# A change to a kernel

A Trainium2 kernel in raw Bass. Each change is traced through the code before it is run; then its result is given, and at the end why.

## The inputs

From the reference program:

~~~python
kernel_name = 'mk_perceiver_d1_seqx_r4_0f7a23'
~~~

The reference program's inputs, by name, type and shape:

~~~text
x: float32 [8, 64, 256]
ctx_1024: float32 [8, 1601, 256]
mask_BxSxS2_bf0: bool [8, 64, 1601]
L0_xattn_Wq: float32 [256, 256]
L0_xattn_bq: float32 [256]
L0_xattn_Wk: float32 [256, 256]
L0_xattn_bk: float32 [256]
L0_xattn_Wv: float32 [256, 256]
L0_xattn_bv: float32 [256]
L0_xattn_Wo: float32 [256, 256]
L0_xattn_bo: float32 [256]
L0_attn_Wq: float32 [16, 16, 256]
L0_attn_bq: float32 [16, 16]
L0_attn_Wk: float32 [16, 16, 256]
L0_attn_bk: float32 [16, 16]
L0_attn_Wv: float32 [16, 16, 256]
L0_attn_bv: float32 [16, 16]
L0_attn_Wo: float32 [256, 256]
L0_attn_bo: float32 [256]
L0_ffn_W_r: float32 [256, 256]
L0_ffn_W_k: float32 [256, 256]
L0_ffn_W_v: float32 [256, 256]
L0_ffn_mu_r: float32 [256]
L0_ffn_mu_k: float32 [256]
~~~

## The kernel

This version passes the check below. Parts that the changes do not touch are left out, as marked.

~~~python
import concourse.bass as bass
from concourse import mybir
from contextlib import ExitStack
F32 = mybir.dt.float32
F32R = mybir.dt.float32r
BF16 = mybir.dt.bfloat16
I32 = mybir.dt.int32
U8 = mybir.dt.uint8
ALU = mybir.AluOpType
ACT = mybir.ActivationFunctionType
AX = mybir.AxisListType
P = 128
C_ID, C_PAIR, C_HEAD, C_SIDE = 0, 128, 160, 168
CONSTS = 176
class Ring:
    def __init__(self, banks, filled, freed, per_batch=0):
        self.banks, self.filled, self.freed = banks, filled, freed
        self.n, self.turns = len(banks), per_batch // len(banks)
    def bank(self, u):
        return self.banks[u % self.n]
    def count(self, u, batch):
        return batch * self.turns + u // self.n if self.turns else u // self.n
    def wait_free(self, eng, u, batch=0):
        if u >= self.n:
            eng.wait_ge(self.freed[u % self.n], self.count(u, batch))
    def wait_filled(self, eng, u, batch=0):
        eng.wait_ge(self.filled[u % self.n], self.count(u, batch) + 1)
    def last_fills(self, us):
        last = {}
        for u in us:
            last[u % self.n] = u
        return [(n, u // self.n + 1) for n, u in last.items()]
    def wait_taken(self, eng, us, batch=0):
        for n, count in self.last_fills(us):
            eng.wait_ge(self.freed[n], batch * self.turns + count if self.turns else count)
# ... lines 36 to 38 left out
):
    B, LQ, D = x.shape
    LK = ctx.shape[1]
    H = 16
    DK = D // H
    DH = D // P
    G = H // 2
    PAIR = 2 * DK
    KT = -(-LK // P)
    KTAIL = LK - (KT - 1) * P
    KPAD = KT * P
    CH = 402
    NCH = 4
    KS = NCH * CH
    T = B * LQ
    TJ = T // P
    LAST = B - 1
    QSCALE = -1.0 / DK ** 0.5
    MASKED = 2.0 ** 60
    PADDED = 2.0 ** 100
    EPS = 1e-5
    RSQRT_SEED = 0x5F3759DF
    assert T % P == 0 and KS >= LK and CH % 2 == 0 and 2 * LQ == P
    PT_TILES = [range(0, 2), range(2, 6), range(6, 10), range(10, 13)]
    LAST_PT = len(PT_TILES) - 1
    NV = NC = (KT + 1) // 2
    NK = DH * NCH
    NW = 7
    def turns_of(*turns):
        return [[(item.rstrip("0123456789"), int(item.lstrip("PVCKWYXQ"))) for item in turn.split()] for turn in turns]
    WORK = turns_of(
        "P0 P1 P2 P3 V0 V1 V2",
        "P0 P1 P2 P3 V3 V4 C0 C1",
        "P0 P1 P2 P3 V5 C2 V6 C3",
        "P0 P1 P2 P3 C4 C5 C6",
        "P0 P1 P2 P3 K0 K1 K2",
        "P0 P1 P2 P3 K3 K4 K5",
        "P0 P1 P2 P3 K6",
        "P0 P1 P2 P3 K7",
    )
    WORK_LAST = turns_of(
        "P0 P1 P2 P3 V0 V1 V2",
        "P0 P1 P2 P3 V3 V4 V5",
        "P0 P1 P2 P3 V6 W0 W1",
        "P0 P1 P2 P3 Y0 Y1 Y2 W2",
        "P0 P1 P2 P3 W3 W4 W5",
        "P0 P1 P2 P3 W6 X0 X1",
        "P0 P1 P2 P3 X2 QK0",
        "P0 P1 P2 P3 QK1 QK2",
    )
    EARLY = TJ - 1
    def uses(work):
        order = [("P", g, n) if kind == "P" else (kind, n) for g in range(G) for kind, n in work[g]]
        return {item: n for n, item in enumerate(order)}
    USE, USE_LAST = uses(WORK), uses(WORK_LAST)
    PER = len(USE)
    PIECES = [range(0, 4), range(4, 8), range(8, 12), range(12, KT)]
    XQ = {item: n for n, item in enumerate([("X", 0), ("X", 1), ("Q", 0), ("Q", 1)])}
    FIRST = [("C", n) for n in range(NC)] + [("K", n) for n in range(NK)]
    FUSE = {item: n for n, item in enumerate(FIRST)}
    BASE = len(FIRST)
    STAGES = ["Y", "X", "QK", "V", "S0", "S1", "T0", "T1", "O", "OT", "Y2", "X3", "F", "FV"]
    SKEW = [0, 1, 2, 3]
    TAIL = sorted(((n, j) for n in range(len(STAGES)) for j in range(TJ) if j >= EARLY or n >= 3),
                  key=lambda nj: (nj[0] + SKEW[nj[1]], nj[1]))
    TAIL = [(STAGES[n], j) for n, j in TAIL]
    TUSE = {item: n for n, item in enumerate(TAIL)}
    with ExitStack() as stack:
        def sb(name, shape, dt):
            return stack.enter_context(nc.sbuf_tensor(name, shape, dt))
        def sem(name):
            return stack.enter_context(nc.semaphore(name))
        context = sb("context", [P, KT, D], F32)
        ctxT_hi = sb("ctxT_hi", [P, DH, KPAD], F32R)
        ctxT_lo = sb("ctxT_lo", [P, DH, KPAD], F32R)
        keysT = sb("keysT", [P, 2, DH, KS], F32)
        k_stack = sb("k_stack", [3 * PAIR, G, KS], F32R)
        q_stack = sb("q_stack", [3 * PAIR, G, P], F32R)
        probs = sb("probs", [P, 2, KPAD], F32)
        probsT = sb("probsT", [P, 4, KT, P], F32)
        values = sb("values", [P, KT, D], F32)
        mask_b = sb("mask_b", [P, LK], U8)
        mask_add = sb("mask_add", [P, KS], BF16)
        wk_hi = sb("wk_hi", [P, DH, D], F32R)
        wk_lo = sb("wk_lo", [P, DH, D], F32R)
        wv_hi = sb("wv_hi", [P, DH, D], F32R)
        wv_lo = sb("wv_lo", [P, DH, D], F32R)
        wo = sb("wo", [P, DH, D], F32)
        attnT = sb("attnT", [P, DH, T], F32)
        xres = sb("xres", [P, TJ, D], F32)
        cst = sb("cst", [P, CONSTS], F32)
        cols = sb("cols", [P, 2, DH], F32)
        q_scale = sb("q_scale", [P, 2], F32)
        q_bias = sb("q_bias", [P, DH, 2], F32)
        bv_row = sb("bv_row", [P, 2, D], F32)
        bo_row = sb("bo_row", [P, D], F32)
        xmin = sb("xmin", [P, 2], F32)
        psums = sb("psums", [P, G], F32)
        precip = sb("precip", [P, 4], F32)
        pair_recip = sb("pair_recip", [P, 4, PAIR], F32)
        recipT = sb("recipT", [P, P], F32)
        prod = sb("prod", [P, 2, LQ], F32)
        stats = sb("stats", [P, TJ, 6], F32)
# ... lines 142 to 144 left out
        newton_bits = sb("newton_bits", [P, 1, TJ], I32)
        sbv_col = sb("sbv_col", [P, 3, DH], F32)
        sbo_row = sb("sbo_row", [P, D], F32)
        mus = sb("mus", [P, 2, 2, DH], F32)
# ... lines 149 to 156 left out
        flat_k = keysT[:, :, :, :].rearrange("p a b c -> p (a b c)")
        def part(flat, at, *shape):
            size = 1
            for s in shape:
                size *= s
            v = flat[:, at:at + size]
            if len(shape) == 2:
                return v.rearrange("p (a b) -> p a b", b=shape[1])
            if len(shape) == 3:
                return v.rearrange("p (a b c) -> p a b c", b=shape[1], c=shape[2])
            return v.rearrange("p (a b c d) -> p a b c d", b=shape[1], c=shape[2], d=shape[3])
# ... lines 168 to 173 left out
        Q_LO_TILE = 4608 // (KT * P)
        score_banks = stack.enter_context(nc.psum_tensor("score_banks", [P, NCH, 512], F32))
        ring_banks = [stack.enter_context(nc.psum_tensor(f"ring{n}", [P, 512], F32)) for n in range(3)]
        pv_bank = stack.enter_context(nc.psum_tensor("pv_bank", [P, 512], F32))
        q_dram = nc.dram_tensor("q_pairs", (2, B, DH, P, P), F32, kind="Internal").ap()
# ... lines 179 to 215 left out
        ring = Ring(ring_banks, [sem(f"filled{n}") for n in range(3)], [sem(f"freed{n}") for n in range(3)], PER)
        xq = Ring([score_banks[:, n, :] for n in range(NCH)], [sem(f"xq_filled{n}") for n in range(4)], [sem(f"xq_freed{n}") for n in range(4)])
        tail_banks = [score_banks[:, n, :] for n in range(NCH)] + [r[:, :] for r in ring_banks] + [pv_bank[:, :]]
        tring = Ring(tail_banks, [sem(f"tfilled{n}") for n in range(8)], [sem(f"tfreed{n}") for n in range(8)])
        assert PER % 3 == 0
        def use(item, last=False):
            return BASE + (USE_LAST if last else USE)[item]
# ... lines 223 to 225 left out
        def wT(n):
            return wT6[:, n] if n < 6 else wT1
        W_Q, W_K, W_V, W_O, W_FR, W_FK, W_FV = range(NW)
        HH = H // DH
        VW = DK + 1
        at_k = NW * DH * D
        xn2 = part(flat_k, at_k, TJ, D)
        xnT2 = part(flat_k, at_k + TJ * D, TJ, DH, P)
        q2T = part(flat_k, 0, TJ, DH, P)
        k2T = part(flat_k, TJ * D, TJ, DH, P)
        xrT = part(flat_k, 2 * TJ * D, TJ, DH, P)
        xkT = part(flat_p, TJ * 2 * D, TJ, DH, P)
# ... lines 238 to 248 left out
        xn3_ready = sem("xn3_ready")
# ... lines 250 to 253 left out
        def wait_qk(eng, j):
            if j < EARLY:
                ring.wait_taken(eng, [use(("QK", j), True)], LAST)
            else:
                tring.wait_taken(eng, [TUSE["QK", j]])
        max2 = sb("max2", [P, TJ, DH, HH], F32)
        recip2 = sb("recip2", [P, TJ, H], F32)
        def load_context(eng, b):
            src = ctx[b] if type(b) is int else \
                ctx.rearrange("b s d -> (b s d)")[bass.ds(b, LK * D)].rearrange("(s d) -> s d", d=D)
            eng.dma_start(context[:, 0:KT - 1, :],
                          src[0:(KT - 1) * P, :].rearrange("(t p) d -> p t d", p=P)).then_inc(context_loaded, 16)
            eng.dma_start(context[0:KTAIL, KT - 1, :], src[(KT - 1) * P:LK, :]).then_inc(context_loaded, 16)
        def stackings(g, b):
            return (b + 1) * 48 + (48 if g == 1 else 0)
        SMALL = 16 * 10
        PADS = 3
        block = stack.enter_context(nc.Block())
        @block.sync
        def _(sp):
            sp.dma_start(xres[:, :, :], x.rearrange("(j b) q d -> (b q) j d", b=2)).then_inc(x_loaded, 16)
            sp.dma_start(cst[:, :], consts).then_inc(x_loaded, 16)
            def load_mask(b):
                for h2 in range(2):
                    src = mask[b] if type(b) is int else \
                        mask.rearrange("b q s -> (b q s)")[bass.ds(b, LQ * LK)].rearrange("(q s) -> q s", s=LK)
                    sp.dma_start(mask_b[h2 * LQ:(h2 + 1) * LQ, :], src).then_inc(mask_loaded, 16)
            def load_q(b, second, pairs=range(4), loaded=None):
                for n, which in enumerate((0, 1, 0)):
                    src = q_dram[which, b, second] if type(b) is int else \
                        q_dram.rearrange("w b h r c -> (w b h r c)")[bass.ds(b + (which * B * DH + second) * P * P, P * P)]\
                        .rearrange("(r c) -> r c", c=P)
                    g = second * 4 + pairs[0]
                    sp.dma_start(q_stack[n * PAIR:(n + 1) * PAIR, g:g + len(pairs), :].bitcast(F32),
                                 src.rearrange("(p r) c -> r p c", p=4)[:, pairs[0]:pairs[-1] + 1])\
                      .then_inc(loaded or (q_second_loaded if second else q_first_loaded), 16)
            def stack_keys(half, pairs=range(4)):
                for p in pairs:
                    g = 4 * half + p
                    for n, which in enumerate((0, 0, 1)):
                        sp.dma_start(k_stack[n * PAIR:(n + 1) * PAIR, g, :].bitcast(F32),
                                     keysT[p * PAIR:(p + 1) * PAIR, which, half, :])\
                          .then_inc(stacked[g], 16)
            def load_piece(n):
                tiles = PIECES[n]
                full = min(tiles[-1] + 1, KT - 1)
                if full > tiles[0]:
                    sp.dma_start(context[:, tiles[0]:full, :],
                                 ctx[0, tiles[0] * P:full * P, :].rearrange("(t p) d -> p t d", p=P)).then_inc(piece_loaded[n], 16)
                if full <= tiles[-1]:
                    sp.dma_start(context[0:KTAIL, KT - 1, :], ctx[0, (KT - 1) * P:LK, :]).then_inc(piece_loaded[n], 16)
            def load_w(n, w):
                sp.dma_start(w_raw[:, n], w.rearrange("(t p) n -> p t n", p=P)).then_inc(w_loaded[n], 16)
# ... lines 307 to 335 left out
            def body(b, more):
                def known(v):
                    return v if type(v) is int else sp.snap(v)
                in_loop = type(b) is not int
                mask_at = known((b + 1) * (LQ * LK) if in_loop else b + 1)
                q_at = known((b + 1) * (DH * P * P) if in_loop else b + 1)
                context_at = known((b + 2) * (LK * D) if in_loop else b + 2)
                made = known(b + 1)
                half_scored, scored = known(b * G + G // 2), known(b * G + G)
                turns = known(b * ring.turns)
                transposed = known(turns + (use(("C", NC - 1)) // 3 + 1))
                projected = [[(n, known(turns + c)) for n, c in ring.last_fills([use(("K", half * NCH + n)) for n in range(NCH)])]
                             for half in range(DH)]
                sp.wait_ge(mask_ready, made)
                sp.nop(nofuse=True)
                load_mask(mask_at)
                sp.wait_ge(scores_ready, half_scored)
                sp.nop(nofuse=True)
                load_q(q_at, 0)
                if more:
                    sp.wait_ge(ring.filled[use(("C", NC - 1)) % 3], transposed)
                    sp.nop(nofuse=True)
                    load_context(sp, context_at)
                for n, count in projected[0]:
                    sp.wait_ge(ring.freed[n], count)
                    sp.nop(nofuse=True)
                stack_keys(0)
                sp.wait_ge(scores_ready, scored)
                sp.nop(nofuse=True)
                load_q(q_at, 1)
                for n, count in projected[1]:
                    sp.wait_ge(ring.freed[n], count)
                    sp.nop(nofuse=True)
                stack_keys(1)
# ... lines 370 to 383 left out
        def _(pool):
            for n, v in enumerate((bq, bk)):
                pool.dma_start(cols[:, n, :], v.rearrange("(t p) -> p t", p=P),
                               allow_slow_non_contiguous=True).then_inc(bias_loaded, 16)
# ... lines 388 to 394 left out
            pool.dma_start(wo[:, :, :], Wo.rearrange("(t p) n -> p t n", p=P)).then_inc(small_loaded, 16)
            for n, v in enumerate((sbq, sbk, sbv)):
                pool.dma_start(sbv_col[:, n, :], v.rearrange("h d -> (h d)").rearrange("(t p) -> p t", p=P),
                               allow_slow_non_contiguous=True)\
                    .then_inc(small_loaded, 16)
            pool.dma_start(sbo_row[:, :], sbo.rearrange("(a n) -> a n", a=1).broadcast_to([P, D]))\
                .then_inc(small_loaded, 16)
            for n, v in enumerate((mu_r, mu_k)):
                pool.dma_start(mus[:, n, 0, :], v.rearrange("(t p) -> p t", p=P),
                               allow_slow_non_contiguous=True).then_inc(small_loaded, 16)
            pool.wait_ge(w_hi_ready, 2)
            nc.gpsimd.tensor_tensor(wv_lo[:, :, :], w_raw[:, 2], wv_hi[:, :, :], ALU.subtract).then_inc(wv_ready, 1)
            for which, (src, ready, count) in enumerate(((q_pair_hi, q_hi_ready, 2), (q_pair_lo, q_lo_ready, 3))):
                pool.wait_ge(ready, count)
                for half in range(DH):
# ... lines 410 to 413 left out
            for j in range(TJ):
                nc.gpsimd.tensor_tensor(xres[:, j, :], xres[:, j, :], bo_row[:, :], ALU.add).then_inc(bo_added, 1)
            def add_bias(j):
                pool.wait_ge(xn2_ready, j + 1)
                nc.gpsimd.tensor_tensor(xres[:, j, :], xres[:, j, :], sbo_row[:, :], ALU.add).then_inc(bias_added, 1)
            for j in range(EARLY):
                add_bias(j)
            pool.wait_ge(pv_free, 2 * B + 1)
            for j in range(TJ):
                wait_qk(pool, j)
                if j >= 2:
                    tring.wait_filled(pool, TUSE["S1", j - 2])
                for b2 in range(2):
                    nc.gpsimd.tensor_tensor(
                        k2_diag[:, (j % 2) * 4 + 2 + b2],
                        k2T[:, j, 1, b2 * LQ:(b2 + 1) * LQ].unsqueeze(1).broadcast_to([P, HH, LQ]),
                        head_mask.unsqueeze(2).broadcast_to([P, HH, LQ]), ALU.mult).then_inc(diag_ready[1], 1)
                if j == 1:
                    add_bias(TJ - 1)
        @block.scalar
        def _(act):
            def copy(dst, src):
                return nc.scalar.activation(dst, src, ACT.Copy)
            def context_hi(n, u, b):
                tiles = min(2, KT - 2 * n)
                width = P * tiles if n < NC - 1 else KTAIL
                ring.wait_filled(act, u, b)
                src = ring.bank(u)[:, :].rearrange("p (t k) -> p t k", t=DH)[:, :, 0:width]
                copy(ctxT_hi[:, :, 2 * n * P:2 * n * P + width], src).then_inc(hi_ready, 1)
            def keys_hi(n, u, b, first=False):
                half, c = divmod(n, NCH)
                ring.wait_filled(act, u, b)
                if c == 0 and not first:
                    for g in range(4 * half, 4 * half + 4):
                        act.wait_ge(stacked[g], stackings(g, b))
                nc.scalar.activation(keysT[:, 0, half, c * CH:(c + 1) * CH].bitcast(F32R), ring.bank(u)[:, 0:CH],
                                     ACT.Identity, bias=cols[:, 1, half:half + 1]).then_inc(hi_ready, 1)
            def exps(b, g):
                s = b * G + g
                act.wait_ge(masked_ready, s + 1)
                nc.scalar.activation(probs[:, g % 2, 0:KS], probs[:, g % 2, 0:KS], ACT.Exp,
                                     bias=xmin[:, g % 2:g % 2 + 1], scale=-1.0,
                                     accum_out=psums[:, g:g + 1]).then_inc(probs_ready, 1)
            def take_qk(j, bank, freed):
                for n, dst in enumerate((q2T, k2T)):
                    for half in range(DH):
                        at = (n * DH + half) * P
                        last = nc.scalar.activation(dst[:, j, half], bank[:, at:at + P], ACT.Identity,
                                                    bias=sbv_col[:, n, half:half + 1])
                last.then_inc(freed, 1)
            for n in range(NC):
                context_hi(n, FUSE["C", n], 0)
                if n == 2:
                    for half in range(DH):
                        xq.wait_filled(act, XQ["X", half])
                        copy(xnT[:, half, :], xq.bank(XQ["X", half])).then_inc(xq.freed[XQ["X", half]], 1)
                if n == 3:
                    for i, hi in ((1, wk_hi), (2, wv_hi)):
                        act.wait_ge(w_loaded[i], 16)
                        copy(hi[:, :, :], w_raw[:, i]).then_inc(w_hi_ready, 1)
                if n == NC - 1:
                    act.wait_ge(q_scale_ready, 1)
                    for half in range(DH):
                        xq.wait_filled(act, XQ["Q", half])
                        for h2 in range(2):
                            last = nc.scalar.activation(
                                q_pair[:, half, :, h2, :], xq.bank(XQ["Q", half]).rearrange("p (b q) -> p b q", q=LQ),
                                ACT.Identity, bias=q_bias[:, half, h2:h2 + 1], scale=q_scale[:, h2:h2 + 1])
                        last.then_inc(xq.freed[XQ["Q", half]], 1)
            xq.wait_taken(act, [XQ["Q", half] for half in range(DH)])
            for lo, hi in ((0, 1), (1, B)):
                copy(q_pair_hi[:, :, lo:hi].rearrange("p t b a q -> p t (b a q)").bitcast(F32R),
                     q_pair[:, :, lo:hi].rearrange("p t b a q -> p t (b a q)")).then_inc(q_hi_ready, 1)
                for n in range(NK) if lo == 0 else ():
                    keys_hi(n, FUSE["K", n], 0, first=True)
            exps(0, 0)
            def body(b, last):
                for g in range(G):
                    if g == Q_LO_TILE:
                        act.wait_ge(q_lo_stored, 32)
                    for kind, n in (WORK_LAST if last else WORK)[g]:
                        u = use(("P", g, n) if kind == "P" else (kind, n), last)
                        if kind == "P":
                            ring.wait_filled(act, u, b)
                            bank, tiles = ring.bank(u), PT_TILES[n]
                            done = copy(probsT[:, g % 4, tiles[0]:tiles[-1] + 1, :],
                                        bank[:, 0:len(tiles) * P].rearrange("p (t c) -> p t c", c=P))
                            if g % 4 == 3 and n == LAST_PT:
                                done = copy(recipT[:, :], bank[:, 3 * P:4 * P])
                            done.then_inc(ring.freed[u % 3], 1)
                        if kind == "P" and n == LAST_PT and g < G - 1:
                            exps(b, g + 1)
                        elif kind == "P" and n == LAST_PT and not last:
                            exps(b + 1, 0)
                        if kind == "C":
                            context_hi(n, u, b)
                        if kind == "W":
                            ring.wait_filled(act, u, b)
                            copy(wT(n)[:, :, :], ring.bank(u)[:, :].rearrange("p (t d) -> p t d", t=DH))\
                                .then_inc(ring.freed[u % 3], 1)
                        if kind == "K":
                            keys_hi(n, u, b)
                        if kind == "X":
                            ring.wait_filled(act, u, b)
                            nc.scalar.activation(xnT2[:, n].rearrange("p t c -> p (t c)"), ring.bank(u)[:, 0:D], ACT.Copy)\
                                .then_inc(ring.freed[u % 3], 1)
                        if kind == "QK":
                            ring.wait_filled(act, u, b)
                            take_qk(n, ring.bank(u), ring.freed[u % 3])
            with act.Fori(0, LAST) as b:
                body(b, False)
            body(LAST, True)
            act.wait_ge(pv_free, 2 * B + 1)
            for stage, j in TAIL:
                u = TUSE[stage, j]
                if stage in ("Y", "O", "Y2", "FV"):
                    continue
                tring.wait_filled(act, u)
                bank, freed = tring.bank(u), tring.freed[u % tring.n]
                if stage == "X":
                    copy(xnT2[:, j].rearrange("p t c -> p (t c)"), bank[:, 0:D]).then_inc(freed, 1)
                elif stage == "QK":
                    take_qk(j, bank, freed)
                elif stage == "V":
                    for h2 in range(2):
                        last = nc.scalar.activation(
                            v2[:, 2 * j:2 * j + 2, :, h2 * VW:h2 * VW + DK].rearrange("p b g d -> p (b g) d"),
                            bank[:, :].rearrange("p (a h d) -> p a h d", h=2, d=DK)[:, :, h2, :],
                            ACT.Identity, scale=pair_mask[:, h2 * DK:h2 * DK + 1])
                    last.then_inc(freed, 1)
                elif stage in ("S0", "S1"):
                    half = int(stage[1])
                    tring.wait_taken(act, [u])
                    rows = p2[:, (j % 2) * 2 + half]
                    nc.scalar.activation(rows, rows, ACT.Exp, scale=DK ** -0.5).then_inc(p2_ready[half], 1)
                elif stage in ("T0", "T1"):
                    if j >= 2:
                        tring.wait_filled(act, TUSE["O", j - 2])
                    copy(p2T[:, (j % 2) * 2 + int(stage[1])], bank[:, :].rearrange("p (g c) -> p g c", c=P))                        .then_inc(freed, 1)
                elif stage == "OT":
                    for half in range(DH):
                        last = nc.scalar.activation(attnT[:, half, j * P:(j + 1) * P], bank[:, half * P:(half + 1) * P],
                                                    ACT.Identity, bias=sbv_col[:, 2, half:half + 1])
                    last.then_inc(freed, 1)
                elif stage == "X3":
                    for n, dst in ((0, xrT), (1, xkT)):
                        for half in range(DH):
                            last = nc.scalar.activation(dst[:, j, half], bank[:, half * P:(half + 1) * P],
                                                        ACT.Copy, scale=mus[:, n, 0, half:half + 1])
                    last.then_inc(scaled_ready, 1)
                elif stage == "F":
                    keys = kaT[:, j].rearrange("p t c -> p (t c)")
                    nc.scalar.activation(keys, bank[:, 0:D], ACT.Relu).then_inc(relu_ready, 1)
                    nc.scalar.activation(gate[:, j], bank[:, D:2 * D], ACT.Tanh, scale=0.5).then_inc(freed, 1)
                    act.wait_ge(relu_ready, j + 1)
                    nc.scalar.activation(keys, keys, ACT.Square).then_inc(ka_ready, 1)
        @block.vector
        def _(dve):
            steps = [0]
            def link(ins):
                steps[0] += 1
                ins.then_inc(dve_step, 1)
                dve.wait_ge(dve_step, steps[0])
            def layernorm(tiles, dst, ready):
                j0, n = tiles[0], len(tiles)
                for j in tiles:
                    last = nc.vector.bn_stats(stats[:, j, :], xres[:, j, :])
                link(last)
                for j in tiles:
                    last = nc.vector.bn_aggr(mv[:, j, :], stats[:, j, :])
                link(last)
                v = [newton[:, i, 0:n] for i in range(3)]
                y, t, bits = newton[:, 3, 0:n], newton[:, 4, 0:n], newton_bits[:, 0, 0:n]
                link(nc.vector.tensor_scalar(v[0], mv[:, j0:j0 + n, 1], EPS, None, ALU.add))
                nc.vector.tensor_scalar(v[1], v[0], 0.25, None, ALU.mult)
                nc.vector.tensor_scalar(v[2], v[0], 0.0625, None, ALU.mult)
                link(nc.vector.tensor_scalar(bits, v[0].bitcast(I32), 1, None, ALU.logical_shift_right))
                link(nc.vector.tensor_scalar(y.bitcast(I32), bits, -1, RSQRT_SEED, ALU.mult, ALU.add))
                for i in range(3):
                    if n == 1:
                        link(nc.vector.scalar_tensor_tensor(out=t, in0=y, scalar=v[i], in1=y, op0=ALU.mult, op1=ALU.mult))
                    else:
                        link(nc.vector.tensor_tensor(t, y, y, ALU.mult))
                        link(nc.vector.tensor_tensor(t, t, v[i], ALU.mult))
                    link(nc.vector.scalar_tensor_tensor(out=y, in0=t, scalar=-3.0, in1=y, op0=ALU.add, op1=ALU.mult))
                link(nc.vector.tensor_scalar(rstd[:, j0:j0 + n], y, -0.125, None, ALU.mult))
                for j in tiles:
                    nc.vector.tensor_scalar(dst[:, j, :], xres[:, j, :], mv[:, j, 0:1], rstd[:, j:j + 1],
                                            ALU.subtract, ALU.mult).then_inc(ready, 1)
            def add_projection(j, bank, freed):
                nc.vector.tensor_tensor(xres[:, j, :], bank[:, 0:D], xres[:, j, :], ALU.add).then_inc(freed, 1)
            dve.wait_ge(x_loaded, 32)
            layernorm(range(TJ), xn, xn_ready)
            dve.wait_ge(bias_loaded, 32)
            nc.vector.tensor_scalar(q_scale[:, :], side_mask, QSCALE, None, ALU.mult)
            for half in range(DH):
                last = nc.vector.tensor_scalar(q_bias[:, half, :], side_mask, cols[:, 0, half:half + 1], QSCALE,
                                               ALU.mult, ALU.mult)
            last.then_inc(q_scale_ready, 1)
            def make_mask(b):
                dve.wait_ge(mask_loaded, (b + 1) * 32)
                nc.vector.tensor_scalar(mask_add[:, 0:LK], mask_b[:, :], MASKED, None, ALU.mult).then_inc(mask_ready, 1)
                dve.wait_ge(mask_ready, b + 1)
            def context_lo(n, u, b, at):
                tiles = min(2, KT - 2 * n)
                width = P * tiles if n < NC - 1 else KTAIL
                dve.wait_ge(hi_ready, at)
                src = ring.bank(u)[:, :].rearrange("p (t k) -> p t k", t=DH)[:, :, 0:width]
                nc.vector.tensor_tensor(ctxT_lo[:, :, 2 * n * P:2 * n * P + width], src,
                                        ctxT_hi[:, :, 2 * n * P:2 * n * P + width], ALU.subtract)\
                    .then_inc(ring.freed[u % 3], 1)
            def keys_lo(n, u, b, at):
                half, c = divmod(n, NCH)
                dve.wait_ge(hi_ready, at)
                nc.vector.scalar_tensor_tensor(
                    out=keysT[:, 1, half, c * CH:(c + 1) * CH].bitcast(F32R), in0=ring.bank(u)[:, 0:CH],
                    scalar=cols[:, 1, half:half + 1], in1=keysT[:, 0, half, c * CH:(c + 1) * CH],
                    op0=ALU.add, op1=ALU.subtract).then_inc(ring.freed[u % 3], 1)
            def mask_scores(b, g):
                dve.wait_ge(scores_ready, b * G + g + 1)
                dve.nop(nofuse=True)
                nc.vector.tensor_tensor_reduce(
                    out=probs[:, g % 2, 0:KS].rearrange("p (n c) -> p n c", n=NCH),
                    in0=score_banks[:, :, 0:CH], in1=mask_add[:, :].rearrange("p (n c) -> p n c", n=NCH),
                    scale=1.0, scalar=3.0e38, op0=ALU.add, op1=ALU.min,
                    accum_out=xmin[:, g % 2:g % 2 + 1]).then_inc(masked_ready, 1)
            HI = NC + NK
            def q_lo(step, half, lo, hi):
                dve.wait_ge(q_hi_ready, step)
                flat = [v[:, half, lo:hi].rearrange("p b a q -> p (b a q)") for v in (q_pair, q_pair_hi, q_pair_lo)]
                return nc.vector.tensor_tensor(flat[2].bitcast(F32R), flat[0], flat[1], ALU.subtract)
            for n in range(NC):
                context_lo(n, FUSE["C", n], 0, n + 1)
                if n == 3:
                    dve.wait_ge(w_hi_ready, 1)
                    nc.vector.tensor_tensor(wk_lo[:, :, :], w_raw[:, 1], wk_hi[:, :, :], ALU.subtract).then_inc(wk_ready, 1)
            q_lo(1, 0, 0, 1)
            q_lo(1, 1, 0, 1).then_inc(q_lo_ready, 1)
            nc.vector.memset(probs[:, :, KS:KPAD], 0.0).then_inc(pv_free, 1)
            for n in range(NK):
                keys_lo(n, FUSE["K", n], 0, NC + n + 1)
                if n == 2:
                    dve.wait_ge(pads_ready, PADS)
                    make_mask(0)
            dve.wait_ge(pv_free, 1)
            mask_scores(0, 0)
            for half in range(DH):
                q_lo(2, half, 1, B).then_inc(q_lo_ready, 1)
            dve.wait_ge(small_loaded, SMALL)
            nc.vector.tensor_scalar(mus[:, :, 1, :], mus[:, :, 0, :], -1.0, 1.0, ALU.mult, ALU.add)
            def body(b, last):
                made = 0
                for g in range(G):
                    if g < G - 1:
                        mask_scores(b, g + 1)
                    elif not last:
                        make_mask(b + 1)
                        mask_scores(b + 1, 0)
                    for kind, n in (WORK_LAST if last else WORK)[g]:
                        u = use(("P", g, n) if kind == "P" else (kind, n), last)
                        if kind == "V":
                            ring.wait_filled(dve, u, b)
                            tiles = min(2, KT - 2 * n)
                            nc.vector.tensor_tensor(
                                values[:, 2 * n:2 * n + tiles, :],
                                ring.bank(u)[:, 0:tiles * D].rearrange("p (t d) -> p t d", d=D),
                                bv_row[:, 0:tiles, :], ALU.add).then_inc(ring.freed[u % 3], 1)
                        elif kind in "CK":
                            made += 1
                            (context_lo if kind == "C" else keys_lo)(n, u, b, (b + 1) * HI + made)
                        elif kind == "Y":
                            if n == 0:
                                dve.wait_ge(bo_added, TJ)
                                dve.wait_ge(tail_w_loaded, 16 * NW)
                            ring.wait_filled(dve, u, b)
                            add_projection(n, ring.bank(u), ring.freed[u % 3])
                            if n == EARLY - 1:
                                ring.wait_taken(dve, [use(("Y", j), last) for j in range(EARLY)], b)
                                layernorm(range(EARLY), xn2, xn2_ready)
                    if g % 4 == 2:
                        h = 2 * b + g // 4
                        dve.wait_ge(probs_ready, b * G + g + 2)
                        nc.vector.reciprocal(precip[:, :], psums[:, g - 2:g + 2]).then_inc(recip_step, 1)
                        dve.wait_ge(recip_step, h + 1)
                        nc.vector.tensor_tensor(
                            pair_recip[:, :, :], precip[:, :].unsqueeze(2).broadcast_to([P, 4, PAIR]),
                            pair_mask.unsqueeze(1).broadcast_to([P, 4, PAIR]), ALU.mult).then_inc(pair_recip_ready, 1)
                    if g % 4 == 3:
                        h = 2 * b + g // 4
                        dve.wait_ge(pv_ready, h + 1)
                        nc.vector.tensor_tensor(prod[:, :, :].rearrange("p h q -> p (h q)"), pv_bank[:, 0:P],
                                                recipT[:, :], ALU.mult).then_inc(prod_ready, 1)
                        dve.wait_ge(prod_ready, h + 1)
                        at = b * LQ
                        dst = attnT[:, g // 4, at:at + LQ] if type(b) is int else attnT[:, g // 4, bass.ds(at, LQ)]
                        nc.vector.tensor_tensor(dst, prod[:, 0, :], prod[:, 1, :], ALU.add).then_inc(pv_free, 1)
            with dve.Fori(0, LAST) as b:
                body(b, False)
            body(LAST, True)
            ones = v2.rearrange("p b g (h d) -> p (b g) h d", h=2)[:, :, :, DK]
            nc.vector.tensor_copy(ones, pair_mask.rearrange("p (h d) -> p h d", h=2)[:, :, 0].unsqueeze(1)
                                  .broadcast_to([P, TJ * 2 * G, 2])).then_inc(ones_ready, 1)
            for stage, j in TAIL:
                if stage in ("X", "QK", "T0", "T1", "OT", "F"):
                    continue
                u = TUSE[stage, j]
                if stage != "V":
                    tring.wait_filled(dve, u)
                bank, freed = tring.bank(u), tring.freed[u % tring.n]
                if stage == "Y":
                    add_projection(j, bank, freed)
                    tring.wait_taken(dve, [u])
                    layernorm([j], xn2, xn2_ready)
                elif stage == "V":
                    wait_qk(dve, j)
                    if j >= 2:
                        tring.wait_filled(dve, TUSE["S0", j - 2])
                    for b2 in range(2):
                        nc.vector.tensor_tensor(
                            k2_diag[:, (j % 2) * 4 + b2],
                            k2T[:, j, 0, b2 * LQ:(b2 + 1) * LQ].unsqueeze(1).broadcast_to([P, HH, LQ]),
                            head_mask.unsqueeze(2).broadcast_to([P, HH, LQ]), ALU.mult).then_inc(diag_ready[0], 1)
                elif stage in ("S0", "S1"):
                    half = int(stage[1])
                    s = bank[:, :].rearrange("p (h k) -> p h k", k=LQ)
                    link(nc.vector.tensor_reduce(max2[:, j, half, :], s, AX.X, ALU.max))
                    if j >= 2:
                        tring.wait_filled(dve, TUSE["T0" if half == 0 else "T1", j - 2])
                    nc.vector.tensor_tensor(p2[:, (j % 2) * 2 + half], s,
                                            max2[:, j, half, :].unsqueeze(2).broadcast_to([P, HH, LQ]),
                                            ALU.subtract).then_inc(freed, 1)
                elif stage == "O":
                    o = bank[:, 0:G * 2 * VW].rearrange("p (h d) -> p h d", d=VW)
                    link(nc.vector.reciprocal(recip2[:, j, :], o[:, :, DK]))
                    nc.vector.tensor_tensor(o2[:, j].rearrange("p (h d) -> p h d", d=DK), o[:, :, 0:DK],
                                            recip2[:, j, :].unsqueeze(2).broadcast_to([P, H, DK]), ALU.mult).then_inc(freed, 1)
                elif stage == "Y2":
                    dve.wait_ge(bias_added, j + 1)
                    add_projection(j, bank, freed)
                    tring.wait_taken(dve, [u])
                    layernorm([j], xn2, xn3_ready)
                elif stage == "X3":
                    dve.wait_ge(scaled_ready, j + 1)
                    for n, dst in ((0, xrT), (1, xkT)):
                        for half in range(DH):
                            mixed = dst[:, j, half].rearrange("p (b q) -> p b q", q=LQ)[:, :, 1:LQ]
                            before = bank[:, half * P:(half + 1) * P].rearrange("p (b q) -> p b q", q=LQ)[:, :, 0:LQ - 1]
                            last = nc.vector.scalar_tensor_tensor(
                                out=mixed, in0=before, scalar=mus[:, n, 1, half:half + 1], in1=mixed,
                                op0=ALU.mult, op1=ALU.add)
                    last.then_inc(freed, 1)
                elif stage == "FV":
                    tring.wait_taken(dve, [TUSE["F", j]])
                    nc.vector.scalar_tensor_tensor(out=gate[:, j], in0=gate[:, j], scalar=1.0, in1=bank[:, 0:D],
                                                   op0=ALU.add, op1=ALU.mult).then_inc(freed, 1)
                    tring.wait_taken(dve, [u])
                    nc.vector.scalar_tensor_tensor(out=xres[:, j, :], in0=gate[:, j], scalar=0.5, in1=xres[:, j, :],
                                                   op0=ALU.mult, op1=ALU.add).then_inc(sum_ready, 1)
        @block.tensor
        def _(pe):
            def transposes(dst, srcs):
                for n, src in enumerate(srcs):
                    rows, width = src.shape[0], src.shape[1]
                    last = nc.tensor.transpose(dst[0:width, n * P:n * P + rows], src, ident[0:rows, 0:rows])
                return last
            def accumulate(dst, terms):
                for n, (a, c) in enumerate(terms):
                    last = nc.tensor.matmul(dst, a, c, start=(n == 0), stop=(n == len(terms) - 1))
                return last
            def three_passes(dst, terms):
                terms = [t for ah, al, bh, bl in terms for t in ((ah, bh), (al, bh), (ah, bl))]
                for n, (a, c) in enumerate(terms):
                    last = nc.tensor.matmul(dst, a, c, start=(n == 0), stop=(n == len(terms) - 1))
                return last
            def context_transposes(n, u, b, wait):
                ring.wait_free(pe, u, b)
                if wait is None:
                    for i, tiles in enumerate(PIECES):
                        if 2 * n in tiles or min(2 * n + 1, KT - 1) in tiles:
                            pe.wait_ge(piece_loaded[i], 16)
                elif n == 0:
                    pe.wait_ge(context_loaded, wait)
                bank = ring.bank(u)
                for half in range(DH):
                    for t in range(2 * n, min(2 * n + 2, KT)):
                        rows = P if t < KT - 1 else KTAIL
                        at = half * 2 * P + (t - 2 * n) * P
                        last = nc.tensor.transpose(bank[:, at:at + rows],
                                                   context[0:rows, t, half * P:(half + 1) * P], ident[0:rows, 0:rows])
                last.then_inc(ring.filled[u % 3], 1)
            def project_keys(n, u, b, first):
                half, c = divmod(n, NCH)
                ring.wait_free(pe, u, b)
                cs = slice(half * P, (half + 1) * P)
                ks = slice(c * CH, (c + 1) * CH)
                three_passes(ring.bank(u)[:, 0:CH],
                             [(wk_hi[:, t, cs], wk_lo[:, t, cs], ctxT_hi[:, t, ks], ctxT_lo[:, t, ks])
                              for t in range(DH)]).then_inc(ring.filled[u % 3], 1)
            def project_values(n, u, b):
                ring.wait_free(pe, u, b)
                for i, t in enumerate(range(2 * n, min(2 * n + 2, KT))):
                    ks = slice(t * P, (t + 1) * P)
                    last = three_passes(ring.bank(u)[:, i * D:(i + 1) * D],
                                        [(ctxT_hi[:, d, ks], ctxT_lo[:, d, ks], wv_hi[:, d, :], wv_lo[:, d, :])
                                         for d in range(DH)])
                last.then_inc(ring.filled[u % 3], 1)
            def project_output(j, bank, w):
                return accumulate(bank[:, 0:D], [(attnT[:, t, j * P:(j + 1) * P], w[:, t, :]) for t in range(DH)])
            def transpose_tokens(j, bank):
                return transposes(bank, [xn2[:, j, half * P:(half + 1) * P] for half in range(DH)])
            def project_qk(j, bank):
                for n, w in enumerate((W_Q, W_K)):
                    for half in range(DH):
                        at = (n * DH + half) * P
                        last = accumulate(bank[:, at:at + P], [(wT(w)[:, t, half * P:(half + 1) * P], xnT2[:, j, t])
                                                               for t in range(DH)])
                return last
            def scores(b, g):
                if type(b) is not int or b * G + g > 0:
                    pe.wait_ge(masked_ready, b * G + g)
                if g % 4 == 0:
                    pe.wait_ge(q_second_loaded if g else q_first_loaded, (b + 1) * 48)
                pe.wait_ge(stacked[g], stackings(g, b))
                for c in range(NCH):
                    last = nc.tensor.matmul(score_banks[:, c, 0:CH], q_stack[:, g, :],
                                            k_stack[:, g, c * CH:(c + 1) * CH], start=True, stop=True)
                last.then_inc(scores_ready, 1)
            for n in range(NC):
                if n == 3:
                    for half in range(DH):
                        pe.wait_ge(xn_ready, TJ)
                        transposes(xq.bank(XQ["X", half]), [xn[:, j, half * P:(half + 1) * P] for j in range(TJ)])\
                            .then_inc(xq.filled[XQ["X", half]], 1)
                context_transposes(n, FUSE["C", n], 0, None)
                if n == NC - 1:
                    xq.wait_taken(pe, [XQ["X", half] for half in range(DH)])
# ... lines 850 to 861 left out
            def body(b, last_batch):
                for g in range(G):
                    if g < G - 1:
                        scores(b, g + 1)
                    elif not last_batch:
                        scores(b + 1, 0)
                    for kind, n in (WORK_LAST if last_batch else WORK)[g]:
                        u = use(("P", g, n) if kind == "P" else (kind, n), last_batch)
                        if kind == "P":
                            if n == 0:
                                pe.wait_ge(probs_ready, b * G + g + 1)
                            ring.wait_free(pe, u, b)
                            srcs = [probs[:, g % 2, t * P:(t + 1) * P] for t in PT_TILES[n]]
                            if g % 4 == 3 and n == LAST_PT:
                                pe.wait_ge(pair_recip_ready, 2 * b + g // 4 + 1)
                                srcs.append(pair_recip[:, :, :].rearrange("p a b -> p (a b)"))
                            transposes(ring.bank(u), srcs).then_inc(ring.filled[u % 3], 1)
                            continue
                        if kind == "V":
                            project_values(n, u, b)
                        elif kind == "C":
                            context_transposes(n, u, b, (b + 1) * 32)
                        elif kind == "W":
                            ring.wait_free(pe, u, b)
                            if n == 0:
                                pe.wait_ge(tail_w_loaded, 16 * NW)
                            for half in range(DH):
                                for t in range(DH):
                                    at = half * D + t * P
                                    last = nc.tensor.transpose(ring.bank(u)[:, at:at + P],
                                                               w_nat[:, n, t, half * P:(half + 1) * P], ident)
                            last.then_inc(ring.filled[u % 3], 1)
                        elif kind == "Y":
                            ring.wait_free(pe, u, b)
                            project_output(n, ring.bank(u), wo).then_inc(ring.filled[u % 3], 1)
                        elif kind == "X":
                            ring.wait_free(pe, u, b)
                            pe.wait_ge(xn2_ready, n + 1)
                            transpose_tokens(n, ring.bank(u)).then_inc(ring.filled[u % 3], 1)
                        elif kind == "QK":
                            ring.wait_taken(pe, [use((k, m), True) for k, m in (("X", n), ("W", NW - 1))], b)
                            ring.wait_free(pe, u, b)
                            project_qk(n, ring.bank(u)).then_inc(ring.filled[u % 3], 1)
                        else:
                            if n == 0:
                                ring.wait_taken(pe, [use(("C", m)) for m in range(NC)], b)
                            project_keys(n, u, b, False)
                    if g % 4 == 3:
                        need = [use(("P", i, f), last_batch) for i in range(g - 3, g + 1) for f in range(len(PT_TILES))]
                        if g == 3:
                            need = [use(("V", n), last_batch) for n in range(NV)] + need
                        pe.wait_ge(pv_free, 2 * b + g // 4 + 1)
                        ring.wait_taken(pe, need, b)
                        for t in range(KT):
                            for p in range(4):
                                ch = (g - 3 + p) * PAIR
                                last = nc.tensor.matmul(pv_bank[p * PAIR:(p + 1) * PAIR, 0:P],
                                                        values[:, t, ch:ch + PAIR], probsT[:, p, t, :],
                                                        start=(t == 0), stop=(t == KT - 1))
                        last.then_inc(pv_ready, 1)
            with pe.Fori(0, LAST) as b:
                body(b, False)
            body(LAST, True)
            ring.wait_taken(pe, [use(("P", G - 1, f), True) for f in range(len(PT_TILES))] + [use(("QK", EARLY - 1), True)], LAST)
            pe.wait_ge(masked_ready, B * G)
            pe.wait_ge(pv_free, 2 * B + 1)
            for stage, j in TAIL:
                u = TUSE[stage, j]
                tring.wait_free(pe, u)
                bank = tring.bank(u)
                if stage == "Y":
# ... lines 933 to 936 left out
                elif stage == "QK":
                    tring.wait_taken(pe, [TUSE["X", j]])
                    last = project_qk(j, bank)
                elif stage == "V":
# ... lines 941 to 959 left out
                elif stage == "O":
                    tring.wait_taken(pe, [TUSE[s, j] for s in ("V", "T0", "T1")])
                    if j == 0:
                        pe.wait_ge(ones_ready, 1)
# ... lines 964 to 968 left out
                elif stage == "OT":
                    tring.wait_taken(pe, [TUSE["O", j]])
                    last = transposes(bank, [o2[:, j, half * P:(half + 1) * P] for half in range(DH)])
                elif stage == "Y2":
                    tring.wait_taken(pe, [TUSE["OT", j]])
                    last = project_output(j, bank, wT(W_O))
                elif stage == "X3":
                    pe.wait_ge(xn3_ready, j + 1)
                    last = transpose_tokens(j, bank)
                elif stage == "F":
                    tring.wait_taken(pe, [TUSE["X3", j]])
                    for half in range(DH):
                        accumulate(bank[:, half * P:(half + 1) * P],
                                   [(wT(W_FK)[:, t, half * P:(half + 1) * P], xkT[:, j, t]) for t in range(DH)])
                    last = accumulate(bank[:, D:2 * D], [(xrT[:, j, t], wT(W_FR)[:, t, :]) for t in range(DH)])
                else:
                    pe.wait_ge(ka_ready, j + 1)
                    last = accumulate(bank[:, 0:D], [(kaT[:, j, t], wT(W_FV)[:, t, :]) for t in range(DH)])
                last.then_inc(tring.filled[u % tring.n], 1)
_INS = ["x", "ctx_1024", "mask_BxSxS2_bf0",
        "L0_xattn_Wq", "L0_xattn_bq", "L0_xattn_Wk", "L0_xattn_bk", "L0_xattn_Wv", "L0_xattn_bv",
# ... lines 990 to 993 left out
def shape_constants(np):
    c = np.zeros((P, CONSTS), np.float32)
    row = np.arange(P)
    c[:, C_ID:C_ID + P] = np.eye(P, dtype=np.float32)
    c[:, C_PAIR:C_PAIR + 32] = (row[:, None] // 64) == (np.arange(32)[None, :] // 16)
    c[:, C_HEAD:C_HEAD + 8] = (row[:, None] // 16) == np.arange(8)[None, :]
    c[:, C_SIDE:C_SIDE + 2] = (row[:, None] // 16) % 2 == np.arange(2)[None, :]
    return c
def kernel(**inputs):
# ... lines 1003 to 1008 left out
    for name in _INS:
        a = _np.ascontiguousarray(inputs[name])
        arrays[f"in_{name}_dram"] = a
        args.append(nc.dram_tensor(f"in_{name}_dram", a.shape, _mybir.dt.from_np(a.dtype), kind="ExternalInput").ap())
    a = shape_constants(_np)
    arrays["in_consts_dram"] = a
    args.append(nc.dram_tensor("in_consts_dram", a.shape, _mybir.dt.from_np(a.dtype), kind="ExternalInput").ap())
    args.append(nc.dram_tensor("out_0_dram", (8, 64, 256), _mybir.dt.float32, kind="ExternalOutput").ap())
# ... lines 1017 to 1020 left out
~~~

## The check

Each version is built for the chip and then run in the instruction-level simulator with its race detector on. The run must end, and the outputs must be finite and agree with the reference within bounds. A version can fail by a data race, a semaphore race, a deadlock, NaN or inf, wrong values, a read of memory that it has not written, or a refusal by the build. The simulator fills memory that was never written with NaN and refuses most reads of bytes that still belong to an earlier tile.

## Change 1, to the kernel above

~~~diff
--- before.py
+++ after.py
@@ -99,6 +99,7 @@
     BASE = len(FIRST)
     STAGES = ["Y", "X", "QK", "V", "S0", "S1", "T0", "T1", "O", "OT", "Y2", "X3", "F", "FV"]
     SKEW = [0, 1, 2, 3]
+    NORM_TILES = [range(0, 3), range(3, 4)]
     TAIL = sorted(((n, j) for n in range(len(STAGES)) for j in range(TJ) if j >= EARLY or n >= 3),
                   key=lambda nj: (nj[0] + SKEW[nj[1]], nj[1]))
     TAIL = [(STAGES[n], j) for n, j in TAIL]
@@ -517,9 +518,6 @@
                             ring.wait_filled(act, u, b)
                             nc.scalar.activation(xnT2[:, n].rearrange("p t c -> p (t c)"), ring.bank(u)[:, 0:D], ACT.Copy)\
                                 .then_inc(ring.freed[u % 3], 1)
-                        if kind == "QK":
-                            ring.wait_filled(act, u, b)
-                            take_qk(n, ring.bank(u), ring.freed[u % 3])
             with act.Fori(0, LAST) as b:
                 body(b, False)
             body(LAST, True)
@@ -681,6 +679,14 @@
                         elif kind in "CK":
                             made += 1
                             (context_lo if kind == "C" else keys_lo)(n, u, b, (b + 1) * HI + made)
+                        elif kind == "QK":
+                            ring.wait_filled(dve, u, b)
+                            for i, dst in enumerate((q2T, k2T)):
+                                for half in range(DH):
+                                    at = (i * DH + half) * P
+                                    done = nc.vector.tensor_scalar(dst[:, n, half], ring.bank(u)[:, at:at + P],
+                                                                   sbv_col[:, i, half:half + 1], None, ALU.add)
+                            done.then_inc(ring.freed[u % 3], 1)
                         elif kind == "Y":
                             if n == 0:
                                 dve.wait_ge(bo_added, TJ)
@@ -750,8 +756,10 @@
                 elif stage == "Y2":
                     dve.wait_ge(bias_added, j + 1)
                     add_projection(j, bank, freed)
-                    tring.wait_taken(dve, [u])
-                    layernorm([j], xn2, xn3_ready)
+                    tiles = next(t for t in NORM_TILES if j in t)
+                    if j == tiles[-1]:
+                        tring.wait_taken(dve, [TUSE["Y2", i] for i in tiles])
+                        layernorm(tiles, xn2, xn3_ready)
                 elif stage == "X3":
                     dve.wait_ge(scaled_ready, j + 1)
                     for n, dst in ((0, xrT), (1, xkT)):
~~~

### Trace

1. The diff, hunk by hunk.
 - Hunk 1 adds `NORM_TILES = [range(0, 3), range(3, 4)]`, host-side indices only.
 - Hunk 2 removes the ScalarE arm for kind `"QK"` in the looped work: `ring.wait_filled`, four activations into `q2T`/`k2T`, and one increment of `ring.freed[u % 3]`.
 - Hunk 3 adds a VectorE arm for `"QK"`: a wait on `ring.filled`, four `tensor_scalar` adds reading the ring bank and `sbv_col`, writing `dst[:, n, half]`, and one increment of `ring.freed[u % 3]`.
 - Hunk 4 changes the VectorE stage `"Y2"`. The layernorm into `xn2`, with `xn3_ready`, runs once per group of `NORM_TILES`, behind `tring.wait_taken` on all of the group's Y2 uses.

2. Operands of hunk 3. The input is `ring.bank(u)[:, at:at + P]`, with `at` = 0, 128, 256, 384, so it ends at column 512 of one bank. The output is fp32 SBUF, [128, 128]. The scalar is a [P, 1] fp32 column. There is one PSUM tensor input, which VectorE may read. The inner index is named `i`, so `n` keeps the token tile number. Is `sbv_col` loaded by then? VectorE runs `dve.wait_ge(small_loaded, SMALL)` before its first `body`, and the pool DMAs into `sbv_col` increment `small_loaded`. Legal and loaded.

3. Who fills and frees the ring around QK? `BASE` = 7 + 8 = 15. In `WORK_LAST` the order positions are QK0 = 48, turn 7's P0..P3 = 49..52, QK1 = 53, QK2 = 54. The uses are 63, 64..67, 68, 69, on slots 0, (1, 2, 0, 1), 2, 0. P2 of turn 7 (use 66) waits for use 63 to be freed, and QK2 (use 69) waits for P2. Each slot's frees therefore stay one behind another although ScalarE frees P and VectorE frees QK. The count that `wait_qk` asks for QK0 is 7*18 + 22 on `freed[0]`, which is reached only by QK0's own increment. One increment was removed and one added, so no total shifts.

4. Can the new VectorE wait block itself? Turn 6 on VectorE runs `mask_scores(b, 7)`, QK0, then the reciprocal step with `probs_ready` at b*8 + 8. On TensorE turn 6 is `scores(b, 7)`, P0..P3, X2, QK0. QK0 needs X0 and W6 taken, both by ScalarE, and use 60 freed, which is P2 of turn 6, also by ScalarE. None of these needs VectorE's later reciprocal. Turn 7's P3 needs `pair_recip_ready` at 2*b + 2, issued on VectorE after QK0, whose fill precedes turn 7 on TensorE. QK1 and QK2 are filled before the PV matmuls, and VectorE waits `pv_ready` only after them. No cycle here.

5. Do the bytes of `q2T`/`k2T` still have readers? They are `flat_k` columns 0..2047, over `keysT`. The key stackings read them, and TensorE's `scores` waits `stacked[g]` for every g up to 7 before it fills QK0. The alias of `w_nat` is in lines left out. In any case TensorE issued W6's transposes before QK0, and the Trainium skill's TensorE page says matmuls complete in program order, so VectorE's `ring.wait_filled` covers those reads.

6. Does the tail reuse QK1's bank too soon? The TensorE wait before the tail lists turn 7's P uses and QK2. Slot 2 is asked only for use 65, not for QK1 at 68. However QK2's increment comes from VectorE after its QK1 reads on a strict FIFO queue, and TensorE also waits `pe.wait_ge(pv_free, 2 * B + 1)`, whose last increment VectorE issues after QK2. ScalarE's removed `wait_filled` leaves nothing bare: its tail begins with the same `pv_free` wait. `q2T`/`k2T` for tile 3 is still written by `take_qk` in the tail, a separate slice.

7. Hunk 4. The position of each stage in `TAIL` is sorted by `(nj[0] + SKEW[nj[1]], nj[1])`, with `SKEW = [0, 1, 2, 3]`. Y2 is stage 10, X3 is 11, F is 12.
 - Y2 of tile 0 has key 10.
 - Key 11 in order of tile: X3 of 0, Y2 of 1, OT of 2, O of 3.
 - Key 12: F of 0, X3 of 1, Y2 of 2, OT of 3.
 - Key 13: FV of 0, F of 1, X3 of 2, Y2 of 3.
 So TensorE meets X3 of tile 0 before Y2 of tile 1 and well before Y2 of tile 2.

8. When does `xn3_ready` first rise? On VectorE, Y2 of tile 0: `tiles` = range(0, 3), `tiles[-1]` = 2, so `j == tiles[-1]` is false and only `add_projection` runs. Y2 of tile 1 is the same. In this group only Y2 of tile 2 calls `layernorm(tiles, xn2, xn3_ready)`, and its inner loop raises the semaphore to 1, 2, 3. Nothing printed increments `xn3_ready` elsewhere; the old code gave one increment per tile at its own Y2.

9. Is there a wait between? TensorE's arm for `"X3"` is `pe.wait_ge(xn3_ready, j + 1)`, so tile 0 needs 1. VectorE needs `tring.wait_filled(dve, TUSE["Y2", 2])` before that layernorm. TensorE produces that fill with `project_output(j, bank, wT(W_O))` for j = 2, which stands in its one program after X3 of tile 0. TensorE waits for VectorE's layernorm at Y2 of tile 2, and that waits for TensorE's later matmul. VectorE itself reaches X3 of tile 0 first and stops at `tring.wait_filled(dve, u)` for it, so it cannot advance to Y2 of tile 2 either. ScalarE stops at its own X3 fill. The cycle closes on every schedule.

10. Could a queue reorder TensorE's work past the wait? The skill's TensorE page allows only LDWEIGHTS to be pulled ahead of in-flight matmuls; matmuls stay in order, so Y2 of tile 2 cannot start. The shapes of the three-tile layernorm are no issue: `layernorm(range(EARLY), xn2, xn2_ready)` uses the same three tiles and takes the `n > 1` branch. The second group, `range(3, 4)`, is never reached.

11. Weighing. The move of QK to VectorE closes on `ring.wait_filled(dve, u)`, `small_loaded` and `pv_free`; no race is seen before the tail. The grouped layernorm demands Y2 of tile 2 before X3 of tile 0, while `TAIL` issues them the other way round. The forecast is a hang at TensorE's `xn3_ready` wait for tile 0, certain whatever the timing.

Verdict before the run: it deadlocks (chance of passing: 2 in 100).

### Result

The version deadlocked.

~~~text
DeadlockException: Deadlock detected!
simulate(): machine quiescent with 21 timeline(s) still parked — deadlock:
  core 0 I-1313: parked on SemWait { wait: SyncWait { sync_type: semaphore, id: 168, ant_name: Some("tfilled5"), wait_mode: sem_ge_imm, wait_value: Some(4), wait_reg: None }, receive_overhead_ns: 11 }
  core 0 I-2828: parked on SemWait { wait: SyncWait { sync_type: semaphore, id: 186, ant_name: Some("xn3_ready"), wait_mode: sem_ge_imm, wait_value: Some(1), wait_reg: None }, receive_overhead_ns: 29 }
  core 0 I-292: parked on SemWait { wait: SyncWait { sync_type: semaphore, id: 190, ant_name: Some("sum_ready"), wait_mode: sem_ge_imm, wait_value: Some(1), wait_reg: None }, receive_overhead_ns: 0 }
  core 0 I-2943: parked on SemWait { wait: SyncWait { sync_type: semaphore, id: 96, ant_name: Some("barrier_Pool_Activation_PE_DVE_SP_gather"), wait_mode: sem_ge_imm, wait_value: Some(4), wait_reg: None }, receive_overhead_ns: 8 }
  core 0 I-771: parked on SemWait { wait: SyncWait { sync_type: semaphore, id: 168, ant_name: Some("tfilled5"), wait_mode: sem_ge_imm, wait_value: Some(4), wait_reg: None }, receive_overhead_ns: 8 }
[cut]
~~~

## Trying a fix

Steps 7 to 9 found it. I-2828 parked on xn3_ready at value 1 is the X3 wait for tile 0; tfilled5 at 4 and sum_ready at 1 follow from it. The repair orders X3, F and FV by their group's last tile, so the three-tile layernorm stays.

~~~diff
--- before.py
+++ after.py
@@ -102,5 +102,6 @@
     NORM_TILES = [range(0, 3), range(3, 4)]
     TAIL = sorted(((n, j) for n in range(len(STAGES)) for j in range(TJ) if j >= EARLY or n >= 3),
-                  key=lambda nj: (nj[0] + SKEW[nj[1]], nj[1]))
+                  key=lambda nj: (nj[0] + SKEW[nj[1] if nj[0] <= STAGES.index("Y2")
+                                       else next(t[-1] for t in NORM_TILES if nj[1] in t)], nj[1]))
     TAIL = [(STAGES[n], j) for n, j in TAIL]
     TUSE = {item: n for n, item in enumerate(TAIL)}
~~~

Y2 of tile 2 now has key 12 and X3 of tiles 0 to 2 key 13; all engines share this order. TAIL keeps 47 uses, each freed once. FV of tile 0, use 42, reuses the bank of X3 of tile 0, use 34, which VectorE frees first. Stages up to Y2 keep their relative order. The remaining risk is a left-out alias or a race after the old hang, but the late stages move only later. Chance of passing: 91 in 100.

The patched version passed the check.

The pass confirms that with X3 of tiles 0 to 2 behind Y2 of tile 2 the waits close; it was not run on a chip. The patch cures the fault and gives up the skew of tiles 0 to 2 in X3, F and FV. No other printed place needs it. The forecast's "the late stages move only later" is false: by use, X3 of tile 2 moves from 39 to 36 and F of tile 2 from 42 to 40.

## Why change 1 failed

The rule comes from the code: TensorE, VectorE and ScalarE each run `TAIL` in order, so a wait for a grouped result must stand behind the inputs of the group's last tile. Before the change, Y2 of tile j ran its own layernorm and had a key one below that of X3 of the same tile, so TensorE always issued the fill that the signal needs before it waited for that signal. A chip would hang too (not run), since the cycle lies in the programs' own waits.

The trace in hindsight. Steps 7 to 9 decided it and hold: the keys, the single grouped call and the wait behind it. The parked `xn3_ready` wait confirms step 9. The patched version keeps the QK work on VectorE and the three-tile layernorm and passes, which agrees with steps 2 to 6 for the simulator, though no run tested the QK hunk alone. Step 5 left the alias of `w_nat` open, as its lines are left out. Step 8 rests on the printed increments of `xn3_ready`.

To carry over. When per-tile work that signals per tile is grouped, check in the issue order of the producing engine that every input of the group's last tile is issued before that engine first waits for any result of the group.
